# A change to a kernel

A Trainium2 kernel in raw Bass. Each change is traced through the code before it is run; then its result is given, and at the end why.

## The inputs

From the reference program:

~~~python
kernel_name = 'mk_flamingo_gated_d2_seqx_r2_f53e9f'
~~~

The reference program's inputs, by name, type and shape:

~~~text
x: float32 [8, 512, 512]
ctx_1024: float32 [8, 120, 512]
mask_BxS2_ik0: int32 [8, 120]
g_xattn: float32 [2]
g_ffn: float32 [2]
L0_xattn_W_q: float32 [512, 512]
L0_xattn_W_k: float32 [512, 512]
L0_xattn_W_v: float32 [512, 512]
L0_xattn_W_o: float32 [512, 512]
L0_ffn_Wc: float32 [512, 32, 4]
L0_ffn_bc: float32 [32, 4]
L0_ffn_W1: float32 [32, 4, 512, 32]
L0_ffn_b1: float32 [32, 4, 32]
L0_ffn_W2: float32 [32, 4, 512, 32]
L0_ffn_b2: float32 [32, 4, 512]
L1_xattn_Wq: float32 [512, 512]
L1_xattn_bq: float32 [512]
L1_xattn_Wk: float32 [512, 512]
L1_xattn_bk: float32 [512]
L1_xattn_Wv: float32 [512, 512]
L1_xattn_bv: float32 [512]
L1_xattn_Wo: float32 [512, 512]
L1_xattn_bo: float32 [512]
L1_ffn_W_r: float32 [512, 512]
L1_ffn_W_k: float32 [512, 512]
L1_ffn_W_v: float32 [512, 512]
L1_ffn_mu_r: float32 [512]
L1_ffn_mu_k: float32 [512]
~~~

## The kernel

This version passes the check below. Parts that the changes do not touch are left out, as marked.

~~~python
from collections import namedtuple
from contextlib import ExitStack
import concourse.bass as bass
import numpy as np
from concourse import mybir
ALU = mybir.AluOpType
ACT = mybir.ActivationFunctionType
AX = mybir.AxisListType
F32 = mybir.dt.float32
F32R = mybir.dt.float32r
I32 = mybir.dt.int32
P = 128
B, T, D = 8, 512, 512
S2 = 120
H, DK = 16, 32
C = D // P
NT = T // P
HJ = P // DK
ES, EF, G = 128, 32, 32
NG = B * T // G
GB = T // G
GT = P // G
NTILE = B * NT
# ... lines 24 to 30 left out
def f(ap):
    return ap.bitcast(F32)
EARLY_BYTES = 56800
KB = 1024
# ... lines 35 to 45 left out
FFN_ROOMS = [("a1_wqh", (0, 16 * KB), "f_wh0 f_wl0"), ("a1_pr", (0, 16 * KB), "f_wh1 f_wl1"),
             ("a1_rp", (0, 32 * KB), "f_x4"), ("a1_xn", (0, 8 * KB), "f_mix"), ("a1_permb", (0, 8 * KB), "f_xn"),
             ("a1_x", (2 * X_SPAN, 8 * KB), "f_dif"), ("a1_x", (X_SPAN, 8 * KB), "f_xmkh"),
             ("a1_xth", (-32, 16 * KB + 32), "f_xt f_xmkl"), ("a1_qh", (0, 8 * KB), "f_xmrh"),
             ("a1_ql", (0, 8 * KB), "f_xmrl"), ("a1_bc", (0, 16 * KB), "f_wh2 f_wl2"),
             ("a1_woh", (0, 16 * KB), "f_kh f_kl"), ("a1_ath", (0, 8 * KB), "f_th"), ("a1_atl", (0, 8 * KB), "f_ka f_kk"),
             ("a1_pvs", (0, 4 * KB), "f_tmp"), ("e_b1", (0, 400), "f_mu f_gate f_stats f_mv f_mark f_ve f_rstd")]
# ... lines 53 to 61 stand in the diff
Prepared = namedtuple("Prepared", "load_x load_weight load_constants high_parts low_parts tanh_gate power first_token "
                                  "mixes_low transposed mixes_high norm_first mixes_first transposes banks_back")
class Place:
    def __init__(self, nc, start, end):
        self.nc, self.here, self.end, self.at = nc, start, end, {}
    def __call__(self, name, shape, dt=F32):
        at = -(-self.here // 32) * 32
        self.here = at + 4 * int(np.prod(shape[1:]))
        assert self.here <= self.end, (name, self.here - self.end)
        self.at[name] = at
        return self.nc.alloc_sbuf_tensor_at(name, shape, dt, offset=at)
    def over(self, name, shape, other, dt=F32):
        return self.nc.alloc_sbuf_tensor_at(name, shape, dt, offset=self.at[other])
class Steps:
    def __init__(self, eng, sem, base=0):
        self.eng, self.sem, self.base, self.n = eng, sem, base, 0
    def count(self, ins):
        ins.then_inc(self.sem, 1)
        self.n += 1
    def link(self, ins):
        self.count(ins)
        self.eng.wait_ge(self.sem, self.base + self.n)
class Semaphores:
    def __init__(self, nc):
        self.nc, self.held = nc, []
    def __call__(self, name):
        self.held.append(self.nc.alloc_semaphore(name=name))
# ... lines 89 to 97 left out
def three_passes(pe, out, lhs, rhs, ready=None):
# ... lines 99 to 105 left out
    return last
def keys_and_values(nc, sb, sem, bank, ctx_t, weights, biases, mask, mask_t, x, kh_d, kl_d, v_d, norms_d, following):
    N = B * S2
    HALF = N // 2
# ... lines 110 to 156 stand in the diff
        def load_x(j):
            sp.dma_start(xb[:, j % NX], x[j].rearrange("(t p) d -> p t d", p=P)).then_inc(x_in[j % NX], 16)
        def store_norm(j):
            sp.wait_ge(rstd_done, j + 1)
            sp.dma_start(norms_d[j], norms[:, j]).then_inc(norm_st[min(j, 2)], 16)
        def store_k(lay, u):
            n, m, half = 8 * lay + u, u // 2, u % 2
            rows, cols = slice(m * P, (m + 1) * P), slice(half * HALF, (half + 1) * HALF)
            sp.wait_ge(k_lo, n + 1)
            sp.dma_start(kh_d[lay][rows, cols], f(kh[:, n % NK, :])).then_inc(k_st[n % NK], 16)
            sp.dma_start(kl_d[lay][rows, cols], f(kl[:, n % NK, :])).then_inc(k_st[n % NK], 16)
        def store_v(lay, u):
            n = 8 * lay + u
            sp.wait_ge(v_done, n + 1)
            sp.dma_start(v_d[lay][u * S2:(u + 1) * S2, :], vo[:, n % NV, :]).then_inc(v_st[n % NV], 16)
        load_w(0)
        for c in range(C):
# ... lines 174 to 185 stand in the diff
                    sp.wait_ge(full[b], 2)
# ... lines 187 to 219 stand in the diff
            sp.wait_ge(v_st[i], 16 * 16 // NV)
        sp.wait_ge(norm_st[2], 16 * (B - 2))
    def gpsimd(pool):
        steps = Steps(pool, pchain)
# ... lines 224 to 246 stand in the diff
        def high_parts(i):
# ... lines 248 to 307 stand in the diff
            dve.drain().then_inc(held_done, 1)
# ... lines 309 to 327 stand in the diff
            steps.count(dve.memset(mark[:, :], 0.0))
            for t in range(NT):
                ins = dve.bn_stats(stats[:, t, :], xb[:, j % NX, t, :])
            steps.link(ins)
            steps.count(dve.memset(mark[:, :], 0.0))
            for t in range(NT):
                ins = dve.bn_aggr(mv[:, t, :], stats[:, t, :])
            steps.link(ins)
            if j:
                dve.wait_ge(rstd_done, j)
            dve.tensor_scalar(norms[:, j, 0, :], mv[:, :, 0], 1.0, None, ALU.mult)
            dve.tensor_scalar(ve[:, :], mv[:, :, 1], EPS, None, ALU.add).then_inc(ve_done, 1)
# ... lines 340 to 401 stand in the diff
        self.nc, self.rooms, self.places = nc, rooms, {}
        self.before = {name: at for place in before for name, at in place.at.items()}
    @property
    def at(self):
        return {name: at for place in self.places.values() for name, at in place.at.items()}
    def __call__(self, name, shape, dt=F32):
        for of, (skip, size), names in self.rooms:
# ... lines 409 to 413 left out
    def over(self, name, shape, other, dt=F32):
        return self.nc.alloc_sbuf_tensor_at(name, shape, dt, offset=self.at[other])
class Uses:
    def __init__(self, before, turn, last, after=(), first=None):
        self.before, self.turn, self.last, self.after = before, turn, last, after
# ... lines 419 to 428 left out
            return at
        if known and i == B:
            return at + len(self.first) + len(self.turn) * (B - 2) + len(self.last)
        return i * len(self.turn) + (at + len(self.first) - len(self.turn))
# ... lines 433 to 443 stand in the diff
                 ["score"] * 3 + ["bc"])
# ... lines 445 to 451 stand in the diff
    TW = (("t", TB), ("w", W))
    MT = (("m", M), ("t", TB))
    FOUR = (*TW, ("v", V), ("m", M))
    n_ = lambda s: f"a{lay}_{s}"
    shapes = dict(
        wqh=([P, C, D], F32R), wql=([P, C, D], F32R), woh=([P, C, D], F32R), wol=([P, C, D], F32R),
        kl=([P, C, S2], F32R), mpick=([P, C, S2], F32R), kbd=([P, C, HJ * S2], F32R), vals=([S2, D + 1], F32),
        pick=([S2, C, C, DK], F32), bc=([P, C, C, P], F32R), mx=([P, NT, HJ, DK], F32), ident=([P, P], F32),
        mhalf=([P, NT], F32), gate=([P, 2], F32), part=([P, 1], F32), stats=([P, NT, 6], F32), mv=([P, NT, 2], F32),
# ... lines 461 to 480 left out
    wqh, wql, woh, wol, kl, mpick, kbd, v, pick, bc, mx, ident, mhalf, gate, part, stats, mv, mark, ve, rstd, qh, ql, \
        xth, xtl, pr, ath, atl, pvs, mt, rs, rx, xn, xs = (tile[n] for n in (
# ... lines 483 to 488 left out
    if route:
        xr, mr, wch, wcl, bcol, tie, lg, gmax, perm, chosen = (tile[n] for n in (
# ... lines 491 to 499 left out
    bank = dict(zip(names, eight))
    full, free = {k: sem(n_("full_" + k)) for k in names}, {k: sem(n_("free_" + k)) for k in names}
    x_in, x_st = sem(n_("x_in")), sem(n_("x_st"))
    k_in, kbd_in, v_in = sem(n_("k_in")), sem(n_("kbd_in")), sem(n_("v_in"))
    w_in = [sem(n_(f"w_in{i}")) for i in range(3)]
    c_in = sem(n_("c_in"))
    w_hi, w_lo = [sem(n_(f"w_hi{i}")) for i in range(2)], [sem(n_(f"w_lo{i}")) for i in range(2)]
    const = sem(n_("const"))
    e_hi, e_lo, gated = sem(n_("e_hi")), sem(n_("e_lo")), sem(n_("gated"))
    ve_done, rstd_done = sem(n_("ve_done")), sem(n_("rstd_done"))
    xt_hi, q_hi, a_hi, a_lo = (sem(n_(s)) for s in ("xt_hi", "q_hi", "a_hi", "a_lo"))
    dchain, fchain = sem(n_("dchain")), sem(n_("fchain"))
# ... lines 512 to 522 left out
    prior = lambda i: None if first_turn(i) else i - 1
# ... lines 524 to 533 left out
    def load_x(sp, j):
        sp.dma_start(xs[:, place_of(j)], tokens(io["x"][j])).then_inc(x_in, 16)
# ... lines 536 to 539 left out
        cols = bass.ds(j * S2, S2)
        src = io["kh"].rearrange("(c j p) s -> j p c s", p=DK, j=HJ)
# ... lines 542 to 548 left out
        of = 0 if isinstance(j, int) and j < HALF else 1
        src = io["rp"][of].rearrange("u (c j a t) s d -> (u c) s j t a d", c=2, a=GT, t=NT)
# ... lines 551 to 556 left out
    def load_output_weight(sp):
        sp.dma_start(raw_o[:, :, :], rows(io["wo"])).then_inc(w_in[1], 16)
# ... lines 559 to 577 left out
        steps = Steps(pool, fchain, CONST_STEPS[n][0] if n in CONST_STEPS else 0)
# ... lines 579 to 619 left out
    def spread_tables(pool):
        steps = Steps(pool, fchain, CONST_STEPS[0][1] - 1)
# ... lines 622 to 629 left out
        for q in range(C):
            for d in range(2):
                steps.link(pool.affine_select(out=spread[:, :, q], in_=spread[:, :, q], compare_op=ALU.not_equal,
                                              fill=1.0, base=-8 * q - d, pattern=[[-2, C], [-DK, HJ], [0, DK]],
# ... lines 634 to 654 left out
    def low_parts(eng, i):
        hi, lo, raw = ((wqh, wql, raw_q), (woh, wol, raw_o))[i]
        for c in range(C):
            eng.wait_ge(w_hi[i], c + 1)
            eng.tensor_tensor(lo[:, c], raw[:, c], f(hi[:, c]), ALU.subtract).then_inc(w_lo[i], 1)
    def first_norm(pool, j, cs):
        by_token = mr[:, :].rearrange("q (p a t) -> q a t p", a=2, t=NT)
        mean, rstd_ = by_token[:, 0], by_token[:, 1]
        of = lambda c: xr[:, c].rearrange("q (t p) -> q t p", p=P)
        for c in cs:
            pool.wait_ge(xr_in, 32 * (j + 1))
            pool.tensor_tensor(of(c), of(c), mean, ALU.subtract).then_inc(centred, 1)
        for c in cs:
            pool.wait_ge(centred, C * j + c + 1)
            pool.tensor_tensor(of(c), of(c), rstd_, ALU.mult).then_inc(scaled, 1)
    def first_norm_high(act, j, cs=range(C)):
        for c in cs:
            act.wait_ge(scaled, C * j + c + 1)
            act.activation(xth[:, c], xr[:, c], ACT.Copy).then_inc(xt_hi, 1)
    def first_norm_low(dve, j, cs=range(C)):
        for c in cs:
# ... lines 676 to 682 stand in the diff
    def turned(i, c):
        if i is not None:
            return f"s{c}", S.n(i, "ln1", 0)
        return FOUR[c][0], FOUR[c][1].n(None, "ln1", 0)
    def load_behind(sp, u):
        if u == 6:
            sp.wait_ge(front.cleared, 1)
        if u == 7:
# ... lines 691 to 694 left out
            sp.dma_start(bq[:, :], io["bq"]).then_inc(c_in, 16)
# ... lines 696 to 814 left out
        def power(count):
            pool.wait_ge(ve_done, count + 1)
            pool.tensor_tensor(rstd[:, :], ve[:, :], mhalf[:, :], ALU.pow).then_inc(rstd_done, 1)
# ... lines 818 to 864 left out
    def scalar(act, step_of=None):
# ... lines 866 to 870 left out
        def second_norm(i, cs):
            for c in cs:
                k, uses = TW[c % 2]
                act.wait_ge(full[k], uses.n(i, "ln2", c // 2) + 1)
                act.activation(ath[:, c], bank[k][:, :], ACT.Copy).then_inc(yt_hi, 1)
        def queries(i, ms):
            for m in ms:
                k, uses = WV[m % 2]
                act.wait_ge(full[k], uses.n(i, "q", m // 2) + 1)
                act.activation(qh[:, m], bank[k][:, :], ACT.Identity,
                               bias=bq[:, m:m + 1] if merge else 0.0).then_inc(q_hi, 1)
        def negated_max(i):
            act.wait_ge(full["t"], TB.n(i, "mt", 0) + 1)
            act.activation(mt[:, :], bank["t"][:, :], ACT.Copy, scale=-1.0).then_inc(free["t"], 1)
        def choices_out(i):
            last = isinstance(i, int) and i == B
            act.wait_ge(full["t"], TB.n(i, "chosen", 0) + 1)
            if not last and not (isinstance(i, int) and i == 1):
# ... lines 889 to 898 stand in the diff
            def exp(h):
                g, k = h // HJ, f"s{h % HJ}"
                act.wait_ge(full[k], (S.n(i, "score", g - 1) if g else S.n(prior(i), "score", -1)) + 1)
# ... lines 902 to 905 left out
            def values(g):
                act.wait_ge(full["v"], V.n(i, "pv", g) + 1)
                act.activation(pvs[:, g], bank["v"][:, :], ACT.Copy).then_inc(free["v"], 1)
# ... lines 909 to 966 left out
        def behind(act, p):
            if p == 20:
                act.wait_ge(front.cleared, 1)
            if p == 22:
                act.wait_ge(w_in[2], 16)
                act.activation(b2h[:, :], b2[:, :], ACT.Copy).then_inc(e_hi, 1)
                act.wait_ge(c_in, 16 * 3)
                act.activation(gate[:, :], gate[:, :], ACT.Tanh).then_inc(gated, 1)
            if p == MERGE_AT:
                query_weights_high(act)
            if p == NORM_AT:
                turned_high(None, range(C))
            if p in QUERIES_AT:
                queries(None, (QUERIES_AT.index(p),))
            if p == ROWS_AT:
                negated_max(None)
# ... lines 983 to 998 left out
    def vector(dve, step_of=None):
        steps = Steps(dve, dchain)
# ... lines 1001 to 1012 left out
        def apply(x, count, to=xn):
# ... lines 1014 to 1035 left out
        def second_norm(i, cs):
            for c in cs:
                k = TW[c % 2][0]
                dve.wait_ge(yt_hi, C * (i - 1) + c + 1)
                dve.tensor_tensor(atl[:, c], bank[k][:, :], f(ath[:, c]), ALU.subtract).then_inc(free[k], 1)
        def queries(j, ms):
            for m in ms:
                k = WV[m % 2][0]
                dve.wait_ge(q_hi, C * j + m + 1)
                src, dst = bank[k][:, :], ql[:, m]
                if merge:
                    ins = dve.scalar_tensor_tensor(out=dst, in0=src, scalar=bq[:, m:m + 1], in1=f(qh[:, m]),
                                                   op0=ALU.add, op1=ALU.subtract)
# ... lines 1049 to 1072 stand in the diff
            if p == 26:
                steps = Steps(dve, dchain)
                dve.wait_ge(const, 1)
                steps.link(dve.tensor_reduce(part[:, :], ident[:, :].rearrange("p (a b) -> p b a", b=2)[:, 1, :], AX.X,
# ... lines 1077 to 1079 left out
                dve.tensor_tensor(b2l[:, :], b2[:, :], f(b2h[:, :]), ALU.subtract).then_inc(e_lo, 1)
                dve.wait_ge(gated, 1)
# ... lines 1082 to 1191 left out
    def tensor(pe, banks_read=None, step_of=None):
# ... lines 1193 to 1221 left out
        def queries(i, m):
            k, uses = WV[m % 2]
            pe.wait_ge(free[k], uses.n(i, "q", m // 2))
            cols = slice(m * P, (m + 1) * P)
            three_passes(pe, bank[k][:, :], lambda c: (wqh[:, c, cols], wql[:, c, cols]),
                         lambda c: (xth[:, c, :], xtl[:, c, :]),
                         first_ready(i) if m == 0 else None).then_inc(full[k], 1)
        def max_tile(i, j, r, t):
            k, use = max_bank(i, r, t)
            pe.wait_ge(free[k], use)
            if t == 0:
                pe.wait_ge(q_hi, C * j + r + 1)
            pe.matmul(bank[k][:, 0:HJ * S2], qh[:, r, t * P:(t + 1) * P], kbd[:, r, :], start=True, stop=True)\
              .then_inc(full[k], 1)
        def max_rows(i):
            for t in range(NT):
                k, use = max_bank(i, C - 1, t)
                pe.wait_ge(free[k], use + 1)
            pe.wait_ge(free["t"], TB.n(i, "mt", 0))
            for t in range(NT):
                last = pe.transpose(bank["t"][:, t * P:(t + 1) * P], mx[:, t].rearrange("p a m -> p (a m)"),
                                    ident[:, :])
            last.then_inc(full["t"], 1)
# ... lines 1245 to 1261 left out
        def merge_tile(i, j, t):
# ... lines 1263 to 1266 left out
            out, cols = bank[k], slice(t * P, (t + 1) * P)
# ... lines 1268 to 1275 left out
        def behind(pe, p):
# ... lines 1277 to 1285 left out
            if p in QUERIES_AT:
                m = QUERIES_AT.index(p)
                if m == 0:
                    pe.wait_ge(w_lo[0], C)
                queries(None, m)
            if p in MAXIMA_AT:
                r = MAXIMA_AT.index(p)
                if r == 0:
                    pe.wait_ge(kbd_in, 16 * HJ)
                for t in range(NT):
                    max_tile(None, 0, r, t)
            if p == ROWS_AT:
                max_rows(None)
            if p == 2 * EK - 1:
# ... lines 1300 to 1320 stand in the diff
            three_passes(pe, bank["t"][:, :], lambda c: (wch[:, c, :], wcl[:, c, :]),
                         lambda c: (ath[:, c, :], atl[:, c, :]), second_ready(i)).then_inc(full["t"], 1)
        def choices(i):
            pe.wait_ge(permed, i)
            pe.wait_ge(free["t"], TB.n(i, "chosen", 0))
# ... lines 1326 to 1328 left out
        def turn(i):
# ... lines 1330 to 1410 left out
            for t in range(NT):
                k, uses = WV[t % 2]
                pe.wait_ge(free[k], uses.n(i, "o", t // 2))
                out, cols = bank[k][:, :], slice(t * P, (t + 1) * P)
# ... lines 1415 to 1430 left out
        if route:
# ... lines 1432 to 1446 left out
            pe.wait_ge(free["t"], TB.n(B, "chosen", 0) + 1)
            after[0].gather(pe, 0, 7)
    def banks_free(pe):
        for k, uses in WV:
            pe.wait_ge(free[k], uses.n(B - 1, "o", 1) + 1)
    if merge:
        return Engines(sync, gpsimd, scalar, vector, tensor), banks_free, ident, mhalf, \
# ... lines 1454 to 1460 stand in the diff
    WG, WE = EK // 4, 4 * EJ
    SETS, TS = NTILE // 4, 4
    RB, RO, KS, RW = 6, 4, 8, 4
# ... lines 1464 to 1469 left out
    chosen = sb["weights"]("e_chosen", [P, NTILE, ES])
    flat = gt[0][:, :, :].rearrange("p e n -> p (e n)")
    ring = [x[:, :, :].rearrange("p n d -> p (n d)").rearrange("p (q e d) -> p q e d", e=EJ, d=D) for x in (chosen, xc[1])]
# ... lines 1473 to 1506 left out
        sp.dma_start(chosen[:, tiles], io["chosen"][:, tiles]).then_inc(chosen_in[q], 16)
# ... lines 1508 to 1709 left out
def feed_forward(nc, tile, sem, eight, ident, mhalf, io):
# ... lines 1711 to 1719 left out
    wh, wl = ([tile(f"f_{n}{i}", [P, C, D], F32R) for i in range(3)] for n in ("wh", "wl"))
    raws = [tile.over(f"f_raw{i}", [P, C, D], f"f_wl{i}") for i in range(3)]
    mu, gate = tile("f_mu", [P, 2, C]), tile("f_gate", [P, 1])
# ... lines 1723 to 1726 left out
    ve, rstd = tile("f_ve", [P, NT]), tile("f_rstd", [P, NT])
# ... lines 1728 to 1731 left out
    kh, kl = tile("f_kh", [P, C, T], F32R), tile("f_kl", [P, C, T], F32R)
    th, tmp = tile("f_th", [P, NT, D]), tile("f_tmp", [P, 2, D])
    bank = {k: eight[i] for k, i in BANK.items()}
    full, free = {k: sem(k + "_full") for k in BANK}, {k: sem(k + "_free") for k in BANK}
    w_in, c_in, x_in, x_st = [sem(f"f_w_in{i}") for i in range(3)], sem("f_c_in"), sem("f_x_in"), sem("f_x_st")
    w_hi, w_lo = [sem(f"f_w_hi{i}") for i in range(3)], [sem(f"f_w_lo{i}") for i in range(3)]
    const, gated = sem("f_const"), sem("f_gated")
    ve_done, rstd_done, xn_done = sem("f_ve_done"), sem("f_rstd_done"), sem("f_xn_done")
    stored = sem("f_stored")
    mixed, mix_hi, mix_lo = ([sem(f"f_{n}{a}") for a in "kr"] for n in ("mixed", "mix_hi", "mix_lo"))
    squared, k_hi, k_lo = sem("f_squared"), sem("f_k_hi"), sem("f_k_lo")
    dchain, fchain, out_done = sem("f_dchain"), sem("f_fchain"), sem("f_out_done")
    def load_x(sp, j):
        sp.dma_start(x4[:, j % 4], io["x"][j].rearrange("(t p) d -> p t d", p=P)).then_inc(x_in, 16)
# ... lines 1746 to 1755 left out
    def low_parts(eng, i):
        for c in range(C):
            eng.wait_ge(w_hi[i], c + 1)
            eng.tensor_tensor(wl[i][:, c], raws[i][:, c], f(wh[i][:, c]), ALU.subtract).then_inc(w_lo[i], 1)
# ... lines 1760 to 1762 left out
    def power(pool, j):
        pool.wait_ge(ve_done, j + 1)
        pool.tensor_tensor(rstd[:, :], ve[:, :], mhalf[:, :], ALU.pow).then_inc(rstd_done, 1)
# ... lines 1766 to 1785 left out
    def norm(dve, steps, x, j):
        steps.count(dve.memset(mark[:, :], 0.0))
        for t in range(NT):
            ins = dve.bn_stats(stats[:, t, :], x[:, t, :])
        steps.link(ins)
        steps.count(dve.memset(mark[:, :], 0.0))
        for t in range(NT):
            ins = dve.bn_aggr(mv[:, t, :], stats[:, t, :])
        steps.link(ins)
        dve.tensor_scalar(ve[:, :], mv[:, :, 1], EPS, None, ALU.add).then_inc(ve_done, 1)
        dve.wait_ge(rstd_done, j + 1)
        for t in range(NT):
            dve.tensor_scalar(xn[:, t, :], x[:, t, :], mv[:, t, 0:1], rstd[:, t:t + 1], ALU.subtract, ALU.mult)\
               .then_inc(xn_done, 1)
# ... lines 1800 to 1889 left out
        steps = Steps(dve, dchain, LN_STEPS + C)
# ... lines 1891 to 1919 left out
    def tensor(pe, banks_read):
        pe.wait_ge(w_lo[0], C)
        def turn(i):
# ... lines 1923 to 1940 left out
            for t in range(NT):
                cols = slice(t * P, (t + 1) * P)
# ... lines 1943 to 1951 left out
def build(nc, a, out):
    def dram(name, shape, dt=F32):
        return nc.dram_tensor(name, shape, dt).ap()
    N = B * S2
# ... lines 1956 to 1970 left out
    with ExitStack() as ctx:
        eight = [ctx.enter_context(nc.psum_tensor(f"b{i}", [P, 512], F32)) for i in range(8)]
        sem = Semaphores(nc)
        base, split, top = nc.sbuf_base, nc.sbuf_base + EARLY_BYTES, nc.sbuf_top
        WQ = 4 * 2 * C * D
        spaces = dict(late=Place(nc, split, top), weights=Place(nc, base, split), tables=Place(nc, base + 32 + WQ, split))
        behind, later = [], []
        ex, begun, front = experts(nc, spaces, sem, eight, dict(
            chosen=chosen_d, xn=xn_d.rearrange("b (t p) d -> (b t) p d", p=P), w1=a["w1"], b1=a["b1"], w2=a["w2"],
# ... lines 1980 to 1986 stand in the diff
        numbers = sem.passed(mine, len(sem.held))
        tiles = Tiles(nc, spaces.values(), SECOND_ROOMS)
        l1, banks_free, ident, mhalf, prologue = attention(nc, 1, second, tiles, tiles, sem, eight, later, front)
        behind.append(prologue)
        last_tiles = Tiles(nc, [*spaces.values(), *tiles.places.values()], FFN_ROOMS)
        ffn, prepared = feed_forward(nc, last_tiles, sem, eight, ident, mhalf, third)
# ... lines 1993 to 2061 left out
~~~

## The check

Each version is built for the chip and then run in the instruction-level simulator with its race detector on. The run must end, and the outputs must be finite and agree with the reference within bounds. A version can fail by a data race, a semaphore race, a deadlock, NaN or inf, wrong values, a read of memory that it has not written, or a refusal by the build. The simulator fills memory that was never written with NaN and refuses most reads of bytes that still belong to an earlier tile.

## Change 1, to the kernel above

~~~diff
--- before.py
+++ after.py
@@ -53,9 +53,11 @@
 HALF = B // 2
 Engines = namedtuple("Engines", "sync gpsimd scalar vector tensor")
 LN_STEPS = 4
+QUERIES_AFTER = {23: (0, 1), 24: (2,), 26: (3,)}
+MAXIMA_AFTER = {n: ((n - 24) // 2, (0, 1) if n % 2 == 0 else (2, 3)) for n in range(24, 32)}
 MERGE_AT, NORM_AT, QUERIES_AT, MAXIMA_AT, ROWS_AT = 39, 40, (42, 44, 47, 51), (45, 49, 53, 55), 57
 Ahead = namedtuple("Ahead", "load_weights load_first load_keys load_second load_output_weight constants first_norm query_weights_high first_norm_high "
-                            "first_norm_low")
+                            "first_norm_low begin_act begin_dve begin_pe")
 Begun = namedtuple("Begun", "load_ahead gather evict_act evict_dve on_act chosen")
 Behind = namedtuple("Behind", "load act dve pe")
 Front = namedtuple("Front", "cleared half_written written groups_read spare_banks banks")
@@ -110,47 +112,34 @@
     NB, NK, NV, NX = 4, 3, 4, 2
     w_hl = [(sb(f"kv_wh{i}", [P, C, D], F32R), sb(f"kv_wl{i}", [P, C, D], F32R)) for i in range(3)]
     wh, wl = [a for a, _ in w_hl], [a for _, a in w_hl]
-    ch, cl = sb("kv_ch", [P, C, N], F32R), sb("kv_cl", [P, C, N], F32R)
-    raw, craw = [sb.over(f"kv_raw{i}", [P, C, D], f"kv_wl{i}") for i in range(3)], sb.over("kv_craw", [P, C, N], "kv_cl")
-    mask_i, held, dropped = sb("kv_mask_i", [P, N], I32), sb("kv_held", [P, N]), sb("kv_dropped", [P, N])
-    kraw, kept = sb("kv_kraw", [P, NK, HALF]), sb("kv_kept", [P, NK, HALF])
-    fill = sb.over("kv_fill", [P, HALF], "kv_mask_i")
+    raw = [sb.over(f"kv_raw{i}", [P, C, D], f"kv_wl{i}") for i in range(3)]
+    ch, cl, craw = sb("kv_ch", [P, C, N], F32R), sb("kv_cl", [P, C, N], F32R), sb("kv_craw", [P, C, N])
+    held, dropped = sb("kv_held", [P, N]), sb("kv_dropped", [P, N])
     kh, kl = sb("kv_kh", [P, NK, HALF], F32R), sb("kv_kl", [P, NK, HALF], F32R)
     vo, bvm = sb("kv_vo", [S2, NV, D + 1]), sb("kv_bvm", [S2, 2, D])
     bk, bv = sb("kv_bk", [P, C]), sb("kv_bv", [S2, D])
     mcol_i, vm = sb("kv_mcol_i", [S2, B], I32), sb("kv_vm", [S2, B])
-    share, empty, mean = sb("kv_share", [P, B]), sb("kv_empty", [P, B]), sb("kv_mean", [P, 2, B // 2])
+    share, empty, mean = sb("kv_share", [P, B]), sb("kv_empty", [P, B]), sb("kv_mean", [P, C, B])
     stats, mv, mark = sb("kv_stats", [P, NT, 6]), sb("kv_mv", [P, NT, 2]), sb("kv_mark", [P, 1])
     ve, mhalf, norms = sb("kv_ve", [P, NT]), sb("kv_mhalf", [P, NT]), sb("kv_norms", [P, B, 2, NT])
-    xb = sb("kv_xb", [P, NX, NT, D])
+    xb, mask_i = sb("kv_xb", [P, NX, NT, D]), sb("kv_mask_i", [P, N], I32)
     full = [sem(f"kv_full{i}") for i in range(NB)]
     ctx_in, bias_in = [sem(f"kv_ctx_in{c}") for c in range(C)], sem("kv_bias_in")
     w_in = [sem(f"kv_w_in{i}") for i in range(4)]
     hi_done, lo_done = sem("kv_hi_done"), sem("kv_lo_done")
     k_hi, k_lo, v_done = sem("kv_k_hi"), sem("kv_k_lo"), sem("kv_v_done")
     k_st, v_st = [sem(f"kv_k_st{i}") for i in range(NK)], [sem(f"kv_v_st{i}") for i in range(NV)]
-    mask_in, held_done, vm_done = sem("kv_mask_in"), sem("kv_held_done"), sem("kv_vm_done")
-    k_raw, kept_done, k_new, bvm_done = sem("kv_k_raw"), sem("kv_kept_done"), sem("kv_k_new"), sem("kv_bvm_done")
+    mask_in, held_done, vm_done, bvm_done = sem("kv_mask_in"), sem("kv_held_done"), sem("kv_vm_done"), sem("kv_bvm_done")
+    kept, filled, new_hi, new_lo = (sem("kv_" + s) for s in ("kept", "filled", "new_hi", "new_lo"))
     x_in, norm_st = [sem(f"kv_x_in{i}") for i in range(NX)], [sem(f"kv_norm_st{i}") for i in range(3)]
     const, ve_done, rstd_done = (sem("kv_" + s) for s in ("const", "ve_done", "rstd_done"))
     chain, pchain = sem("kv_chain"), sem("kv_pchain")
-    units = [(0, "k", u) for u in range(8)] + [(0, "v", u) for u in range(8)] + [(1, "k", 0), (1, "k", 1)]
-    for u in range(2, 8):
-        units += [(1, "k", u), (1, "v", u - 2)]
-    units += [(1, "v", 6), (1, "v", 7)]
-    assert sorted(units) == [(lay, kind, u) for lay in range(2) for kind in "kv" for u in range(8)]
-    SLOT = (0, 1, 2, 0)
-    SPLITS = {3: 1, 9: 2, 14: 3}
-    MASKS, LAST_K = 12, len(units) - 4
-    NORMED, NORMED_HIGH, NORMED_LOW = {12: (0, 1), 14: (2, 3)}, {18: (0, 1), 20: (2, 3)}, {19: (0, 1), 21: (2, 3)}
-    def norm_after(n):
-        return n // 3 if n % 3 == 1 and n // 3 < B else None
-    def stored_after(n):
-        return n // 3 - 1 if n % 3 == 0 and 0 < n // 3 <= B else None
-    def new_key(kind, u):
-        return u - 2 if kind == "k" and u >= 2 else u + 1 if kind == "v" and u >= 5 and u <= 6 else None
-    def stand_in(kind, u):
-        return u - 1 if kind == "k" and u else 7 if kind == "v" and u == 5 else None
+    units = [(lay, kind, u) for lay, kind in ((0, "k"), (0, "v"), (1, "v"), (1, "k")) for u in range(8)]
+    SLOT, TURN_OF = (0, 1, 2, 0), (0, 2, 4, 3)
+    SPLITS, MASKS = {3: 1, 11: 3, 19: 2}, 6
+    KEPT, MEANS, FILLS, RENEW = {9: 0, 10: 1, 12: 2, 13: 3}, {11: 0, 12: 1, 14: 2, 15: 3}, {16: 0, 17: 1, 18: 2, 19: 3}, 23
+    NORMED, NORMED_HIGH, NORMED_LOW = {15: (0, 1), 17: (2, 3)}, {18: (0, 1), 20: (2, 3)}, {20: (0, 1), 21: (2, 3)}
+    QUERY_WEIGHT = 17
     def sync(sp):
         def load_w(i):
             sp.dma_start(raw[SLOT[i]][:, :, :], weights[i].rearrange("(c p) n -> p c n", p=P)).then_inc(w_in[i], 16)
@@ -174,12 +163,12 @@
             sp.dma_start(craw[:, c], ctx_t.rearrange("(c p) n -> p c n", p=P)[:, c]).then_inc(ctx_in[c], 16)
         load_w(1)
         load_x(0)
+        sp.dma_start(mask_i[:, :], mask.rearrange("b s -> (b s)").partition_broadcast(P)).then_inc(mask_in, 16)
+        sp.dma_start(mcol_i[:, :], mask_t).then_inc(mask_in, 16)
         load_x(1)
-        load_w(2)
         sp.dma_start(bk[:, :], biases[0]).then_inc(bias_in, 16)
         sp.dma_start(bv[:, :], biases[1].partition_broadcast(S2)).then_inc(bias_in, 16)
-        sp.dma_start(mask_i[:, :], mask.rearrange("b s -> (b s)").partition_broadcast(P)).then_inc(mask_in, 16)
-        sp.dma_start(mcol_i[:, :], mask_t).then_inc(mask_in, 16)
+        load_w(2)
         for n, (lay, kind, u) in enumerate(units):
             if n == 8:
                 for b in range(NB):
@@ -187,33 +176,30 @@
                 load_w(3)
             if kind == "v":
                 store_v(lay, u)
-            elif not lay:
+            else:
                 store_k(lay, u)
-            if lay and new_key(kind, u) is not None:
-                store_k(lay, new_key(kind, u))
-            j = stored_after(n)
-            if j is not None:
-                store_norm(j)
-            elif n % 3 == 2 and n // 3 + NX < B:
-                j = n // 3 + NX
-                sp.wait_ge(ve_done, j - NX + 1)
-                load_x(j)
+            if n and n % 4 == 0:
+                store_norm(n // 4 - 1)
+            if n % 4 == 2 and n // 4 + NX < B:
+                sp.wait_ge(ve_done, n // 4 + 1)
+                load_x(n // 4 + NX)
             if n == 9:
                 sp.wait_ge(norm_st[0], 16)
+                sp.wait_ge(held_done, 1)
                 following.load_first(sp)
             if n == 12:
                 following.load_weights(sp)
-            if n == 18:
+            if n == 17:
                 for b in range(NK):
                     sp.wait_ge(k_st[b], 32 * len(range(b, 8, NK)))
                 sp.wait_ge(v_st[0], 16)
                 following.load_keys(sp)
-            if n == 22:
+            if n == 23:
                 sp.wait_ge(norm_st[1], 16)
                 following.load_second(sp)
-            if n == LAST_K + 1:
-                sp.wait_ge(full[LAST_K % NB], LAST_K // NB + 1)
-                following.load_output_weight(sp)
+        store_norm(B - 1)
+        sp.wait_ge(full[(len(units) - 1) % NB], len(units) // NB)
+        following.load_output_weight(sp)
         for i in range(NK):
             sp.wait_ge(k_st[i], 32 * len(range(i, 16, NK)))
         for i in range(NV):
@@ -224,23 +210,17 @@
         pool.memset(mhalf[:, :], -0.5)
         steps.link(pool.memset(vo[:, :, D:D + 1], 1.0))
         pool.drain().then_inc(const, 1)
-        def power(j):
-            pool.wait_ge(ve_done, j + 1)
-            pool.tensor_tensor(norms[:, j, 1, :], ve[:, :], mhalf[:, :], ALU.pow).then_inc(rstd_done, 1)
-        for n, (lay, kind, u) in enumerate(units):
-            if lay and kind == "k":
-                half, k = u % 2, u % NK
+        for n in range(len(units)):
+            following.constants(pool, n)
+            if n in KEPT:
+                c = KEPT[n]
                 pool.wait_ge(held_done, 1)
-                pool.wait_ge(k_raw, u + 1)
-                if u >= NK:
-                    pool.wait_ge(k_hi, 8 + u - NK + 1)
-                    pool.wait_ge(k_lo, 8 + u - NK + 1)
-                pool.tensor_tensor(kept[:, k], kraw[:, k], held[:, half * HALF:(half + 1) * HALF],
-                                   ALU.mult).then_inc(kept_done, 1)
-            j = norm_after(n)
-            if j is not None:
-                power(j)
-            following.constants(pool, n)
+                pool.wait_ge(lo_done, C + c + 1)
+                pool.tensor_tensor(craw[:, c], craw[:, c], held[:, :], ALU.mult).then_inc(kept, 1)
+            if n % 4 == 1:
+                j = n // 4
+                pool.wait_ge(ve_done, j + 1)
+                pool.tensor_tensor(norms[:, j, 1, :], ve[:, :], mhalf[:, :], ALU.pow).then_inc(rstd_done, 1)
             if n in NORMED:
                 following.first_norm(pool, 0, NORMED[n])
     def scalar(act):
@@ -248,60 +228,54 @@
             act.wait_ge(w_in[i], 16)
             for c in range(C):
                 act.activation(wh[SLOT[i]][:, c], raw[SLOT[i]][:, c], ACT.Copy).then_inc(hi_done, 1)
-        def new_high(u):
-            n = 8 + u
-            act.wait_ge(k_new, u + 1)
-            act.wait_ge(k_st[n % NK], 32 * (n // NK))
-            act.activation(kh[:, n % NK, :], kept[:, u % NK], ACT.Copy).then_inc(k_hi, 1)
         high_parts(0)
         for c in range(C):
             act.wait_ge(ctx_in[c], 16)
             act.activation(ch[:, c], craw[:, c], ACT.Copy).then_inc(hi_done, 1)
         for n, (lay, kind, u) in enumerate(units):
+            k = (8 * lay + u) % (NK if kind == "k" else NV)
             if n in SPLITS:
                 high_parts(SPLITS[n])
-            if n == 17:
+            if n == QUERY_WEIGHT:
                 following.query_weights_high(act)
-            if kind == "k" and not lay:
-                act.wait_ge(full[n % NB], n // NB + 1)
-                if u >= NK:
-                    act.wait_ge(k_st[u % NK], 32 * (u // NK))
-                act.activation(kh[:, u % NK, :], bank[n % NB][:, 0:HALF], ACT.Copy).then_inc(k_hi, 1)
-            elif kind == "k":
+            if kind == "v" and lay:
+                act.wait_ge(vm_done, 1)
                 act.wait_ge(bias_in, 32)
-                act.wait_ge(full[n % NB], n // NB + 1)
-                if u >= NK:
-                    act.wait_ge(kept_done, u - NK + 1)
-                act.activation(kraw[:, u % NK, :], bank[n % NB][:, 0:HALF], ACT.Identity,
-                               bias=bk[:, u // 2:u // 2 + 1]).then_inc(k_raw, 1)
-            elif not lay:
-                k = u % NV
-                act.wait_ge(full[n % NB], n // NB + 1)
-                if u >= NV:
-                    act.wait_ge(v_st[k], 16 * (u // NV))
-                act.wait_ge(const, 1)
-                act.activation(vo[:, k, 0:D], bank[n % NB][0:S2, :], ACT.Copy).then_inc(v_done, 1)
-            else:
-                act.wait_ge(vm_done, 1)
                 if u >= 2:
                     act.wait_ge(v_done, 8 + u - 1)
                 act.activation(bvm[:, u % 2, :], bv[:, :], ACT.Copy, scale=vm[:, u:u + 1]).then_inc(bvm_done, 1)
-            if lay and new_key(kind, u) is not None:
-                new_high(new_key(kind, u))
+            else:
+                act.wait_ge(full[n % NB], n // NB + 1)
+                if kind == "v":
+                    if u >= NV:
+                        act.wait_ge(v_st[k], 16 * (u // NV))
+                    act.wait_ge(const, 1)
+                    act.activation(vo[:, k, 0:D], bank[n % NB][0:S2, :], ACT.Copy).then_inc(v_done, 1)
+                else:
+                    if lay or u >= NK:
+                        act.wait_ge(k_st[k], 32 * ((8 * lay + u) // NK))
+                    act.activation(kh[:, k, :], bank[n % NB][:, 0:HALF], ACT.Identity,
+                                   bias=bk[:, u // 2:u // 2 + 1] if lay else 0.0).then_inc(k_hi, 1)
             if n in NORMED_HIGH:
                 following.first_norm_high(act, 0, NORMED_HIGH[n])
+            if n == RENEW:
+                act.wait_ge(full[n % NB], n // NB + 1)
+                for c in range(C):
+                    act.wait_ge(filled, c + 1)
+                    act.activation(ch[:, c], craw[:, c], ACT.Copy).then_inc(new_hi, 1)
+            following.begin_act(act, n)
     def vector(dve):
         steps = Steps(dve, chain)
-        by_batch = lambda a: a.rearrange("p (b s) -> p b s", s=S2)
-        def low_parts(hi, lo, whole, before):
+        of_batch = lambda b: slice(b * S2, (b + 1) * S2)
+        def low_parts(hi, lo, whole, count):
             for c in range(C):
-                dve.wait_ge(hi_done, before + c + 1)
+                dve.wait_ge(hi_done, count + c + 1)
                 dve.tensor_tensor(lo[:, c], whole[:, c], f(hi[:, c]), ALU.subtract).then_inc(lo_done, 1)
         def mask_tables():
             dve.wait_ge(mask_in, 32)
             dve.tensor_scalar(dropped[:, :], mask_i[:, :], 0.0, None, ALU.is_equal)
             steps.link(dve.tensor_scalar(held[:, :], mask_i[:, :], 0.0, None, ALU.not_equal))
-            steps.link(dve.tensor_reduce(share[:, :], by_batch(held[:, :]), AX.X, ALU.add))
+            steps.link(dve.tensor_reduce(share[:, :], held[:, :].rearrange("p (b s) -> p b s", s=S2), AX.X, ALU.add))
             dve.tensor_scalar(empty[:, :], share[:, :], 0.0, None, ALU.is_equal)
             steps.link(dve.tensor_scalar(share[:, :], share[:, :], 1.0, None, ALU.max))
             steps.link(dve.reciprocal(share[:, :], share[:, :]))
@@ -309,19 +283,6 @@
             steps.link(dve.tensor_scalar(vm[:, :], mcol_i[:, :], 0.0, None, ALU.not_equal))
             steps.link(dve.tensor_tensor(vm[:, :], vm[:, :], empty[0:S2, :], ALU.max))
             dve.drain().then_inc(vm_done, 1)
-        def stand_ins(u):
-            half, k = u % 2, u % NK
-            dve.wait_ge(kept_done, u + 1)
-            steps.link(dve.tensor_reduce(mean[:, u % 2], by_batch(kept[:, k]), AX.X, ALU.add))
-            steps.link(dve.tensor_tensor(mean[:, u % 2], mean[:, u % 2], share[:, half * 4:half * 4 + 4], ALU.mult))
-            steps.link(dve.tensor_tensor(by_batch(fill[:, :]), by_batch(dropped[:, half * HALF:(half + 1) * HALF]),
-                                         mean[:, u % 2].unsqueeze(2).broadcast_to([P, B // 2, S2]), ALU.mult))
-            dve.tensor_tensor(kept[:, k], kept[:, k], fill[:, :], ALU.add).then_inc(k_new, 1)
-        def new_low(u):
-            n = 8 + u
-            dve.wait_ge(k_hi, n + 1)
-            dve.wait_ge(k_st[n % NK], 32 * (n // NK))
-            dve.tensor_tensor(kl[:, n % NK, :], kept[:, u % NK], f(kh[:, n % NK, :]), ALU.subtract).then_inc(k_lo, 1)
         def norm(j):
             dve.wait_ge(x_in[j % NX], 16 * (j // NX + 1))
             dve.wait_ge(const, 1)
@@ -340,62 +301,80 @@
         low_parts(wh[0], wl[0], raw[0], 0)
         low_parts(ch, cl, craw, C)
         for n, (lay, kind, u) in enumerate(units):
+            k = (8 * lay + u) % (NK if kind == "k" else NV)
             if n in SPLITS:
                 i = SPLITS[n]
-                low_parts(wh[SLOT[i]], wl[SLOT[i]], raw[SLOT[i]], C * (i + 1))
+                low_parts(wh[SLOT[i]], wl[SLOT[i]], raw[SLOT[i]], C * TURN_OF[i])
             if n == MASKS:
                 mask_tables()
             src = bank[n % NB]
-            if kind == "k" and not lay:
-                dve.wait_ge(k_hi, u + 1)
-                if u >= NK:
-                    dve.wait_ge(k_st[u % NK], 32 * (u // NK))
-                dve.tensor_tensor(kl[:, u % NK, :], src[:, 0:HALF], f(kh[:, u % NK, :]), ALU.subtract)\
-                   .then_inc(k_lo, 1)
-            elif kind == "v" and lay:
-                k = (8 + u) % NV
+            if kind == "k":
+                dve.wait_ge(k_hi, 8 * lay + u + 1)
+                if lay or u >= NK:
+                    dve.wait_ge(k_st[k], 32 * ((8 * lay + u) // NK))
+                if lay:
+                    dve.scalar_tensor_tensor(out=kl[:, k, :], in0=src[:, 0:HALF], scalar=bk[:, u // 2:u // 2 + 1],
+                                             in1=f(kh[:, k, :]), op0=ALU.add, op1=ALU.subtract).then_inc(k_lo, 1)
+                else:
+                    dve.tensor_tensor(kl[:, k, :], src[:, 0:HALF], f(kh[:, k, :]), ALU.subtract).then_inc(k_lo, 1)
+            elif lay:
                 dve.wait_ge(full[n % NB], n // NB + 1)
                 dve.wait_ge(v_st[k], 16 * ((8 + u) // NV))
                 dve.wait_ge(bvm_done, u + 1)
                 dve.tensor_scalar(vo[:, k, D:D + 1], vm[:, u:u + 1], 1.0, None, ALU.mult)
                 dve.scalar_tensor_tensor(out=vo[:, k, 0:D], in0=src[0:S2, :], scalar=vm[:, u:u + 1],
                                          in1=bvm[:, u % 2, :], op0=ALU.mult, op1=ALU.add).then_inc(v_done, 1)
-            if lay and new_key(kind, u) is not None:
-                new_low(new_key(kind, u))
-            if lay and stand_in(kind, u) is not None:
-                stand_ins(stand_in(kind, u))
+            if n in MEANS:
+                c = MEANS[n]
+                dve.wait_ge(kept, c + 1)
+                steps.link(dve.tensor_reduce(mean[:, c], craw[:, c].rearrange("p (b s) -> p b s", s=S2), AX.X, ALU.add))
+                steps.link(dve.tensor_tensor(mean[:, c], mean[:, c], share[:, :], ALU.mult))
+            if n in FILLS:
+                c = FILLS[n]
+                for b in range(B):
+                    ins = dve.scalar_tensor_tensor(out=craw[:, c, of_batch(b)], in0=dropped[:, of_batch(b)],
+                                                   scalar=mean[:, c, b:b + 1], in1=craw[:, c, of_batch(b)],
+                                                   op0=ALU.mult, op1=ALU.add)
+                ins.then_inc(filled, 1)
             if n in NORMED_LOW:
                 following.first_norm_low(dve, 0, NORMED_LOW[n])
-            j = norm_after(n)
-            if j is not None:
-                norm(j)
+            if n % 4 == 1:
+                norm(n // 4)
+            if n == RENEW:
+                for c in range(C):
+                    dve.wait_ge(new_hi, c + 1)
+                    dve.tensor_tensor(cl[:, c], craw[:, c], f(ch[:, c]), ALU.subtract).then_inc(new_lo, 1)
+            following.begin_dve(dve, n)
     def tensor(pe):
         for n, (lay, kind, u) in enumerate(units):
             i = 2 * lay + (kind == "v")
             if n:
-                pe.wait_ge(lo_done, C * (i + 2))
+                pe.wait_ge(lo_done, C * (TURN_OF[i] + 1 if i else 2))
             if n >= NB:
                 was, of, k = units[n - NB]
-                read_out = v_done if of == "v" else k_raw if was else k_lo
-                pe.wait_ge(read_out, k + 1 + (8 if of == "v" and was else 0))
+                pe.wait_ge(v_done if of == "v" else k_lo, 8 * was + k + 1)
             s = SLOT[i]
             if kind == "k":
                 m, half = u // 2, u % 2
                 cols = slice(half * HALF, (half + 1) * HALF)
+                ready = None
+                if not n:
+                    ready = lambda c: pe.wait_ge(lo_done, C + c + 1)
+                elif lay and not u:
+                    ready = lambda c: pe.wait_ge(new_lo, c + 1)
                 last = three_passes(
                     pe, bank[n % NB][:, 0:HALF],
                     lambda c: (wh[s][:, c, m * P:(m + 1) * P], wl[s][:, c, m * P:(m + 1) * P]),
-                    lambda c: (ch[:, c, cols], cl[:, c, cols]),
-                    None if n else lambda c: pe.wait_ge(lo_done, C + c + 1))
+                    lambda c: (ch[:, c, cols], cl[:, c, cols]), ready)
             else:
                 cols = slice(u * S2, (u + 1) * S2)
                 last = three_passes(pe, bank[n % NB][0:S2, :],
                                     lambda c: (ch[:, c, cols], cl[:, c, cols]),
                                     lambda c: (wh[s][:, c, :], wl[s][:, c, :]))
             last.then_inc(full[n % NB], 1)
+            following.begin_pe(pe, n)
     def banks_read(pe):
-        pe.wait_ge(v_done, 16)
-        pe.wait_ge(k_raw, 8)
+        pe.wait_ge(k_lo, 16)
     return Engines(sync, gpsimd, scalar, vector, tensor), banks_read
 class Tiles:
     def __init__(self, nc, before, rooms):
@@ -433,11 +412,11 @@
 def attention(nc, lay, io, early, late, sem, eight, after, front=None, turned_place=None):
     route, merge = lay == 0, lay == 1
     if route:
-        S = Uses(["max"] * C + ["score"], ["score"] * 3 + ["bc"] + ["max"] * C + ["score"], ["score"] * 3 + ["bc"])
+        S = Uses(["score"], ["score"] * 3 + ["bc"] + ["max"] * C + ["score"], ["score"] * 3 + ["bc"])
         V = Uses(["q"] * 2, ["pv"] * C + ["q"] * 2 + ["o"] * 2, ["pv"] * C + ["o"] * 2)
         W = Uses(["q"] * 2, ["ln2"] * 2 + ["q"] * 2 + ["o"] * 2, ["ln2"] * 2 + ["o"] * 2, ["ln2"] * 2,
                  ["q"] * 2 + ["o"] * 2)
-        TB = Uses(["mt"], ["ln2"] * 2 + ["logits", "chosen", "mt"], ["ln2"] * 2 + ["logits", "chosen"],
+        TB = Uses(["max"] * 8 + ["mt"], ["ln2"] * 2 + ["logits", "chosen", "mt"], ["ln2"] * 2 + ["logits", "chosen"],
                   ["ln2"] * 2 + ["logits", "chosen"], ["mt"])
     else:
         S = Uses(["score"], ["score"] * 3 + ["ln1", "bc"] + ["max"] * C + ["score"],
@@ -445,7 +424,7 @@
         V = Uses(["ln1"] + ["q"] * 2, ["pv"] * C + ["q"] * 2 + ["o"] * 2, ["pv"] * C + ["o"] * 2)
         W = Uses(["merge"] * 2 + ["ln1"] + ["q"] * 2, ["merge"] * 2 + ["q"] * 2 + ["o"] * 2, ["o"] * 2)
         TB = Uses(["merge"] * 2 + ["ln1"] + ["max"] * 8 + ["mt"], ["merge"] * 2 + ["mt"], [])
-    M = Uses([] if route else ["ln1"] + ["max"] * 8, ["sum"], ["sum"])
+    M = Uses(([] if route else ["ln1"]) + ["max"] * 8, ["sum"], ["sum"])
     XS = 3 if merge else 2
     TQ = T // 4
     WV = (("w", W), ("v", V))
@@ -676,7 +655,7 @@
             dve.wait_ge(xt_hi, C * j + c + 1)
             dve.tensor_tensor(xtl[:, c], xr[:, c], f(xth[:, c]), ALU.subtract).then_inc(xt_lo, 1)
     def max_bank(i, r, t):
-        if merge and i is None:
+        if i is None:
             k, uses = MT[t % 2]
             return k, uses.n(None, "max", 2 * r + t // 2)
         return f"s{t}", S.n(i, "max", r)
@@ -889,10 +868,15 @@
                 act.wait_ge(chosen_st, 16 * (i - 1))
             act.activation(after[0].chosen[:, (B - 1) * NT:B * NT] if last else chosen[:, :, :], bank["t"][:, :].rearrange("p (t e) -> p t e", t=NT), ACT.Copy)\
                .then_inc(free["t"], 1)
+        def begin(act, n):
+            if n == 22:
+                act.wait_ge(c_in, 16 * 4)
+                act.activation(gate[:, :], gate[:, :], ACT.Tanh).then_inc(gated, 1)
+            if n in QUERIES_AFTER:
+                queries(None, QUERIES_AFTER[n])
+        if route and step_of is not None:
+            return begin(act, step_of)
         if route:
-            act.wait_ge(c_in, 16 * 4)
-            act.activation(gate[:, :], gate[:, :], ACT.Tanh).then_inc(gated, 1)
-            queries(None, range(C))
             negated_max(None)
         def turn(i):
             last, tail = last_turn(i), route and not first_turn(i)
@@ -1049,24 +1033,27 @@
                 else:
                     ins = dve.tensor_tensor(dst, src, f(qh[:, m]), ALU.subtract)
                 ins.then_inc(free[k], 1)
-        def maxima(i, r):
-            for t in range(NT):
+        def maxima(i, r, ts=range(NT)):
+            for t in ts:
                 k, use = max_bank(i, r, t)
                 dve.wait_ge(full[k], use + 1)
                 dve.tensor_reduce(mx[:, t, :, r], bank[k][:, 0:HJ * S2].rearrange("p (a s) -> p a s", a=HJ),
                                   AX.X, ALU.max).then_inc(free[k], 1)
-        if route:
-            dve.wait_ge(const, 1)
-            steps.link(dve.tensor_reduce(part[:, :], ident[:, :].rearrange("p (a b) -> p b a", b=2)[:, 1, :], AX.X,
-                                         ALU.add))
-            steps.link(dve.tensor_scalar(part[:, :], part[:, :], -1.0, None, ALU.mult))
-            dve.wait_ge(c_in, 16 * 4)
-            dve.wait_ge(gated, 1)
-            queries(0, (0, 1))
-            for r in range(C):
-                maxima(None, r)
-                if r + 2 < C:
-                    queries(0, (r + 2,))
+        def begin(dve, n):
+            if n == 22:
+                steps = Steps(dve, dchain)
+                dve.wait_ge(const, 1)
+                steps.link(dve.tensor_reduce(part[:, :], ident[:, :].rearrange("p (a b) -> p b a", b=2)[:, 1, :], AX.X,
+                                             ALU.add))
+                steps.link(dve.tensor_scalar(part[:, :], part[:, :], -1.0, None, ALU.mult))
+                dve.wait_ge(c_in, 16 * 4)
+                dve.wait_ge(gated, 1)
+            if n in MAXIMA_AFTER:
+                maxima(None, *MAXIMA_AFTER[n])
+            if n in QUERIES_AFTER:
+                queries(0, QUERIES_AFTER[n])
+        if route and step_of is not None:
+            return begin(dve, step_of)
         def behind(dve, p):
             if p == 20:
                 dve.wait_ge(front.cleared, 1)
@@ -1300,21 +1287,23 @@
                 pe.wait_ge(const, 4)
                 front.banks(pe)
                 scores(None, 0, 0)
+        def begin(pe, n):
+            if n == 23:
+                pe.wait_ge(w_lo[0], C)
+            if n in MAXIMA_AFTER:
+                if n == 24:
+                    pe.wait_ge(kbd_in, 16 * HJ)
+                r, ts = MAXIMA_AFTER[n]
+                for t in ts:
+                    max_tile(None, 0, r, t)
+            for m in QUERIES_AFTER.get(n, ()):
+                queries(None, m)
         if step_of is not None:
-            return behind(pe, step_of)
+            return begin(pe, step_of) if route else behind(pe, step_of)
         if route:
-            pe.wait_ge(w_lo[0], C)
-            for m in range(2):
-                queries(None, m)
             pe.wait_ge(const, 4)
-            pe.wait_ge(kbd_in, 16 * HJ)
+            max_rows(None)
             banks_read(pe)
-            for r in range(C):
-                for t in range(NT):
-                    max_tile(None, 0, r, t)
-                if r + 2 < C:
-                    queries(None, r + 2)
-            max_rows(None)
             scores(None, 0, 0)
         def logits(i):
             pe.wait_ge(free["t"], TB.n(i, "logits", 0))
@@ -1454,7 +1443,8 @@
             Behind(load_behind, lambda act, k: scalar(act, k), lambda dve, k: vector(dve, k),
                    lambda pe, k: tensor(pe, None, k))
     ahead = Ahead(load_weights, load_first, load_first_keys, load_second, load_output_weight, constants, first_norm, query_weights_high,
-                  first_norm_high, first_norm_low)
+                  first_norm_high, first_norm_low,
+                  lambda act, n: scalar(act, n), lambda dve, n: vector(dve, n), lambda pe, n: tensor(pe, None, n))
     return Engines(sync, gpsimd, scalar, vector, tensor), ahead
 def experts(nc, sb, sem, eight, io, behind):
     XQ = NTILE // 4
@@ -1980,7 +1970,7 @@
             rp=rp_d), behind)
         mine = len(sem.held)
         l0, ahead = attention(nc, 0, first, Place(nc, base, split), Place(nc, split, top), sem, eight, [begun],
-                              turned_place=Place(nc, top - 8 * KB, top - 4 * KB + 32))
+                              turned_place=Place(nc, top - 4 * KB - 32, top))
         kv, banks_read = keys_and_values(nc, Place(nc, split, top), sem, eight, a["ctx_t"],
                                          [a["k0"], a["v0"], a["k1"], a["v1"]], [a["bk"], a["bv"]], a["mask"],
                                          a["mask_t"], a["x"], kh_d, kl_d, v_d, norms_d, ahead)
~~~

### Trace

**Step 1. Hunks in order.**
- Constants: QUERIES_AFTER and MAXIMA_AFTER are new. Ahead gains begin_act, begin_dve and begin_pe.
- kv buffers: craw becomes its own tile. kraw, kept and fill go; mean becomes [P, C, B]; mask_i moves last. New semaphores are kept, filled, new_hi and new_lo. The unit order becomes k0, v0, v1, k1.
- kv sync: loads are reordered, norms are stored every fourth unit, and load_first also waits for held_done.
- kv gpsimd, scalar, vector: the mask and mean fill act on the context; ch and cl are renewed at n=23.
- kv tensor: new lo_done targets, read-out waits and new_lo.
- Uses: "max" moves from S to TB and M for route. max_bank takes MT for every i None.
- Attention 0: tanh, queries, part and maxima move into begin, between kv units. banks_read is k_lo 16. turned_place moves to the top 4128 bytes.

**Step 2. Weight splits.** hi_done runs: k0 4, context 8, v0 (n=3) 12, v1 (n=11) 16, k1 (n=19) 20. `C * TURN_OF[i]` gives 8, 12, 16 for i=1, 3, 2. The PE waits `C * (TURN_OF[i] + 1)`: 12, 16, 20, and 8 for i=0. Slot 0 is reloaded by load_w(3) at n=8 after full[b] is 2 on all four banks, so units 0 to 7 have been read. These match.

**Step 3. Is craw safe in place?** The pool multiplies craw[:, c] after `lo_done, C + c + 1`. That follows DVE's read, and DVE waited for hi_done, which follows ACT's read. held comes through held_done. Means at n=11, 12, 14, 15 wait for kept 1 to 4, and both instructions are linked, so the later pointer scalar is not stale. Fills at 16 to 19 write eight disjoint 120-column slices, out equal to in1. The increment sits on the last slice, on a strict FIFO engine. All operands are fp32 in SBUF and start at partition 0.

**Step 4. Are the values equal?** Before: (xW+b) masked, plus the mean of the kept keys. Now the mean of x goes through W and b, which is the same by linearity. An all-masked batch gave K=0 and now gives K=b for every position. Scores are then one constant per query, still uniform after softmax, and vm is 1 there through `empty`. For other batches vm zeroes the dropped positions. Equal within rounding.

**Step 5. Renewal.** At n=23 ACT waits full[3] ≥ 6, which is unit 23 itself, the last v1 unit. ch is overwritten after filled c+1, cl after new_hi c+1, and PE unit 24 waits new_lo c+1 per c. Unit 23 needs bank 3 read by unit 19: v_done ≥ 12, from DVE at n=19. There is no cycle.

**Step 6. k and v slots.** For layer 1 u=0, k=8%3=2 and k_st[2] ≥ 64, the stores of 2 and 5. For u=7, k=0 and 160: stores 0, 3, 6, 9, 12. For v u=0, v_st[0] ≥ 32. PE unit 28 waits k_lo ≥ 9, unit 24 waits v_done ≥ 13. Could DVE's ninth v_done precede ACT's eighth? DVE waits bvm_done 1, which ACT issues after its eighth. bk on DVE follows k_hi, after ACT's `bias_in, 32`; ACT reached that at n=16.

**Step 7. Norms.** norm(j) runs at n=4j+1: 1, 13, 29. x2 is loaded at n=2 after ve_done 1, x7 at n=22 after ve_done 6, into slot 1 that norm(5) read. Stores 0 to 6 are at n=4 to 28, store 7 at the end; norm_st[2] reaches 96 = 16*(B-2). load_first at n=9 waits held_done from DVE n=6. The first norm at pool 15 and 17, ACT 18 and 20, DVE 20 and 21 runs forward.

**Step 8. kv space.** Bytes: weights 49152, ch/cl/craw 46080, held/dropped 7680, kh/kl 11520, vo 8224, bvm 4096, bk 32, bv 2048, mcol and vm 64, share/empty/mean 192, stats/mv/mark 160, ve/mhalf/norms 320, xb 16384, mask_i 3840. Sum 149792; with 56800 it is 206592. Against about 212992 usable this leaves 6400 less the base, which is not printed. If mr in the top 4128 bytes meets a kv tile, it meets mask_i first, whose last read precedes held_done. The offsets of kh, kl and vo equal the old ones (102912 and 114432).

**Step 9. Interleaved queries.** PE at n=23 issues queries 0 and 1 after unit 23, n=24 query 2, n=26 query 3. Free counts: query 2 needs free[w] ≥ 1 from DVE n=23, query 3 free[v] ≥ 1. Maxima: n=24 t=0,1 use m and t at count 0; n=25 needs 1 from DVE n=24; n=31 needs 7. q_hi for r=0, 1, 2, 3 is produced at 23, 23, 24, 26, and used at 24, 26, 28, 30. ACT's n=23 work waits only for earlier units. If qh and ql lie over kv_wh0 to kv_wl1, those weights are dead once unit 23 is done; placement is left out.

**Step 10. Banks.** kv uses indices 0 to 3. The old code ran queries on w and v before banks_read, and the s banks only after it. The order of names is left out, but four s banks guarded by banks_read leave w, v, m, t apart from kv. max_rows waits for M and TB uses 6 and 7 plus one, then free["t"] ≥ 8 = TB.n(None, "mt", 0). S loses its four "max" and exp reads S.n, so the counts follow. k_lo ≥ 16 covers the last k1 read-outs; the v1 read-outs were awaited by units 24 to 27.

**Step 11. Does dchain restart?** begin makes `Steps(dve, dchain)` and advances it by 2. The later main call opens with `steps = Steps(dve, dchain)` at 0, while formerly the same object stood at 2. If turns used it unadjusted, the first link would wait for a dchain count already met, and the instruction after it would race. Merge already had this split: its behind at p=26 starts a Steps on dchain and main follows. Turns also take an i that need not be an int, so the base must be set somewhere. Lines 1001 to 1012 and 1082 to 1191 are left out; whether that adjustment covers route is not shown.

**Step 12. Who feeds begin?** ACT n=22 needs c_in 64, PE n=23 needs w_lo[0] 4, PE n=24 kbd_in. kbd is loaded at n=17 and the high query weights are made at n=17. The loads behind c_in and the engine of w_lo[0] are left out. If either lay after the kv programs there would be a cycle; no printed line puts it there.

**Step 13. load_output_weight.** It now waits for full[3] ≥ 8, unit 31, which covers every kv matmul. The earlier wait was for the last k unit only, so cover has grown.

**Step 14. Weighing.** Every printed count closes. The open risks are the dchain base (a data race), then the unseen feeders (deadlock). The riskiest new access is the overwrite of ch and cl at n=23, closed by `act.wait_ge(full[n % NB], n // NB + 1)` and new_lo. The forecast is that it passes, with a data race as the main alternative.

Verdict before the run: it passes the check (chance of passing: 63 in 100).

### Result

The version passed the check.

## Why change 1 passed

A near version failed with a data race:

~~~text
RaceCondition: Single-core race (core 0)
WRITE(a0_mr_99) without proper synchronization with prior op WRITE(kv_xb_135) that updates kv_x_in1 to 32, but this WRITE only waited on kv_x_in1 >= 16. Both are SDMA packets (numbered per (queue, engine) ring, over the whole run, in the order their producers registered them): prior is packets on HWDGE queue of SP (qSPDynamicHW) engines 0,1,2,3,4,5,6,7,8,9,10,11,12,13,14,15 (#29 on engine 0); current is packets on HWDGE queue of SP (qSPDynamicHW) engines 0,1,2,3,4,5,6,7,8,9,10,11,12,13,14,15 (#37 on engine 0): same ring (engine 0), but no packet from #29 up to (not including) #37 carries DMB o [cut]
[cut]
~~~

From that version to this one:

~~~diff
--- before.py
+++ after.py
@@ -115,5 +115,5 @@
     raw = [sb.over(f"kv_raw{i}", [P, C, D], f"kv_wl{i}") for i in range(3)]
     ch, cl, craw = sb("kv_ch", [P, C, N], F32R), sb("kv_cl", [P, C, N], F32R), sb("kv_craw", [P, C, N])
-    mask_i, held, dropped = sb("kv_mask_i", [P, N], I32), sb("kv_held", [P, N]), sb("kv_dropped", [P, N])
+    held, dropped = sb("kv_held", [P, N]), sb("kv_dropped", [P, N])
     kh, kl = sb("kv_kh", [P, NK, HALF], F32R), sb("kv_kl", [P, NK, HALF], F32R)
     vo, bvm = sb("kv_vo", [S2, NV, D + 1]), sb("kv_bvm", [S2, 2, D])
@@ -123,5 +123,5 @@
     stats, mv, mark = sb("kv_stats", [P, NT, 6]), sb("kv_mv", [P, NT, 2]), sb("kv_mark", [P, 1])
     ve, mhalf, norms = sb("kv_ve", [P, NT]), sb("kv_mhalf", [P, NT]), sb("kv_norms", [P, B, 2, NT])
-    xb = sb("kv_xb", [P, NX, NT, D])
+    xb, mask_i = sb("kv_xb", [P, NX, NT, D]), sb("kv_mask_i", [P, N], I32)
     full = [sem(f"kv_full{i}") for i in range(NB)]
     ctx_in, bias_in = [sem(f"kv_ctx_in{c}") for c in range(C)], sem("kv_bias_in")
@@ -186,4 +186,5 @@
             if n == 9:
                 sp.wait_ge(norm_st[0], 16)
+                sp.wait_ge(held_done, 1)
                 following.load_first(sp)
             if n == 12:
@@ -1970,5 +1971,5 @@
         mine = len(sem.held)
         l0, ahead = attention(nc, 0, first, Place(nc, base, split), Place(nc, split, top), sem, eight, [begun],
-                              turned_place=Place(nc, top - 8 * KB, top - 4 * KB + 32))
+                              turned_place=Place(nc, top - 4 * KB - 32, top))
         kv, banks_read = keys_and_values(nc, Place(nc, split, top), sem, eight, a["ctx_t"],
                                          [a["k0"], a["v0"], a["k1"], a["v1"]], [a["bk"], a["bv"]], a["mask"],
~~~

The place easiest to break is `a0_mr`, which lies in the kv region's top bytes and is written by DMA from `following.load_first(sp)` at n=9, while kv is still running. None of SP's waits up to that point, `norm_st[0]` ≥ 16 and ve_done ≥ 2 from n=6 among them, covers the landing of `load_x(3)` or its reader norm(3).

In the near version `kv_xb` was the last tile and `turned_place` began at `top - 8 * KB`. At n=6 `load_x(3)` fills slot 1 and raises `kv_x_in1` to 32. Its reader is norm(3) at n=13. The message names exactly this pair: the `a0_mr_99` write has seen only `kv_x_in1` ≥ 16, which is x1. Both ran on SP's queue, and the rule that decides (message and DMA page) is that a shared ring does not order two DMA writes.

This version puts `mask_i` (3840 bytes) after `xb`, so `xb` ends that much lower, and moves the place to `top - 4 * KB - 32`. What `a0_mr` can then meet first is `mask_i`. Its only readers are the two tensor_scalar ops in `mask_tables()`, before `dve.drain().then_inc(held_done, 1)`, and `sp.wait_ge(held_done, 1)` now precedes the load.

In the original kernel `xb` ended 3936 bytes lower than in the near version, which likely kept it clear of the same place. The base is not printed.

On a chip. No chip run of this version is shown, and a pass in the simulator leaves that open.

The trace in hindsight. The forecast was right. Step 8 decided it: it sums the tiles to 149792, places `mask_i` topmost and closes it with held_done. Its numbers recount.

Step 9 is false in "ACT's n=23 work waits only for earlier units": ACT waits full[3] ≥ 6, unit 23 itself, and its begin queries wait for products PE issues after unit 23. No cycle follows, since PE issues both before unit 24's wait on new_lo.

Steps 9, 10, 11 and 12 leaned on left-out lines for placement, bank names, the dchain base and the feeders. In the simulator the pass rules out the feared dchain race and the missing feeder. Step 14 named ch and cl as riskiest; the near run points to `a0_mr` over `kv_xb`.

To carry over. When a change grows a region whose top bytes are lent early to the next stage, work out which tile now lies there and check that the early load waits for that tile's last reader and for any DMA still writing it; a shared queue does not order two DMA writes.
